# A change to a kernel

A Trainium2 kernel in raw Bass. Each change is traced through the code before it is run; then its result is given, and at the end why.

## The inputs

From the reference program:

~~~python
kernel_name = 'mk_decoder_postln_d4_seqx_r8_ed93b0'
~~~

The reference program's inputs, by name, type and shape:

~~~text
x: float32 [4, 512, 128]
ctx_768: float32 [4, 77, 96]
L0_attn_Wq: float32 [128, 128]
L0_attn_gq: float32 [128]
L0_attn_bq: float32 [128]
L0_attn_Wk: float32 [128, 128]
L0_attn_gk: float32 [128]
L0_attn_bk: float32 [128]
L0_attn_Wv: float32 [128, 128]
L0_attn_gv: float32 [128]
L0_attn_bv: float32 [128]
L0_attn_Wp: float32 [128, 128]
L0_attn_bp: float32 [128]
L0_xattn_Wq: float32 [128, 128]
L0_xattn_bq: float32 [128]
L0_xattn_Wkv: float32 [256, 96]
L0_xattn_bkv: float32 [256]
L0_xattn_Wo: float32 [128, 128]
L0_xattn_bo: float32 [128]
L0_ffn_ln1_weight: float32 [128]
L0_ffn_ln1_bias: float32 [128]
L0_ffn_ln2_weight: float32 [128]
L0_ffn_ln2_bias: float32 [128]
L0_ffn_qkv_weight: float32 [192, 128]
L0_ffn_proj_weight: float32 [128, 128]
L0_ffn_router_weight: float32 [8, 128]
L0_ffn_moe_w1: float32 [8, 128, 256]
L0_ffn_moe_w2: float32 [8, 256, 128]
L1_attn_Win: float32 [128, 128]
L1_attn_b_in: float32 [128]
L1_attn_Wg: float32 [128, 128]
L1_attn_bg: float32 [128]
L1_attn_Wout: float32 [128, 128]
L1_attn_bout: float32 [128]
L1_attn_convw: float32 [128, 3]
L1_attn_convb: float32 [128]
L1_attn_A: float32 [128, 16]
L1_attn_Wb: float32 [128, 16]
L1_attn_bb: float32 [16]
L1_attn_Wc: float32 [128, 16]
L1_attn_bc: float32 [16]
L1_attn_Wdt: float32 [128, 128]
L1_attn_bdt: float32 [128]
L1_xattn_Wq: float32 [128, 128]
L1_xattn_bq: float32 [128]
L1_xattn_Wk: float32 [96, 128]
L1_xattn_bk: float32 [128]
L1_xattn_Wv: float32 [96, 128]
L1_xattn_bv: float32 [128]
L1_xattn_Wo: float32 [128, 128]
L1_xattn_bo: float32 [128]
L1_ffn_ln1_w: float32 [128]
L1_ffn_ln2_w: float32 [128]
L1_ffn_wq: float32 [128, 128]
L1_ffn_wk: float32 [128, 128]
L1_ffn_wv: float32 [128, 128]
L1_ffn_wo: float32 [128, 128]
L1_ffn_gate_w: float32 [8, 128]
L1_ffn_w1: float32 [8, 256, 128]
L1_ffn_w2: float32 [8, 128, 256]
L1_ffn_w3: float32 [8, 256, 128]
L2_attn_w_qkv: float32 [128, 16, 192]
L2_attn_b_qkv: float32 [16, 192]
L2_attn_w_out: float32 [16, 64, 128]
L2_attn_b_out: float32 [128]
L2_xattn_Wq: float32 [128, 512]
L2_xattn_Wk: float32 [96, 512]
L2_xattn_Wv: float32 [96, 512]
L2_xattn_Wout: float32 [512, 128]
L2_xattn_bout: float32 [128]
L2_ffn_g1: float32 [128]
L2_ffn_g2: float32 [128]
L2_ffn_wq: float32 [128, 128]
L2_ffn_wk: float32 [128, 32]
L2_ffn_wv: float32 [128, 32]
L2_ffn_wo: float32 [128, 128]
L2_ffn_gate: float32 [128, 4]
L2_ffn_w1: float32 [4, 128, 384]
L2_ffn_w2: float32 [4, 384, 128]
L2_ffn_w3: float32 [4, 128, 384]
L3_attn_Wq: float32 [128, 128]
L3_attn_Wk: float32 [128, 128]
L3_attn_Wv: float32 [128, 128]
L3_attn_Wr: float32 [128, 128]
L3_xattn_Wq: float32 [128, 1024]
L3_xattn_Wk: float32 [96, 1024]
L3_xattn_Wv: float32 [96, 1024]
L3_xattn_Wo: float32 [1024, 128]
L3_xattn_bo: float32 [128]
L3_xattn_q_down: float32 [128, 32]
L3_xattn_q_up: float32 [32, 1024]
L3_xattn_q_alpha: float32 [1]
L3_xattn_k_down: float32 [96, 32]
L3_xattn_k_up: float32 [32, 1024]
L3_xattn_k_alpha: float32 [1]
L3_xattn_v_down: float32 [96, 32]
L3_xattn_v_up: float32 [32, 1024]
L3_xattn_v_alpha: float32 [1]
L3_xattn_o_down: float32 [1024, 32]
L3_xattn_o_up: float32 [32, 128]
L3_xattn_o_alpha: float32 [1]
L3_xattn_Wk_ipa: float32 [96, 1024]
L3_xattn_Wv_ipa: float32 [96, 1024]
L3_ffn_router_weight: float32 [16, 128]
L3_ffn_e_bias: float32 [16]
L3_ffn_gate_w: float32 [16, 64, 128]
L3_ffn_up_w: float32 [16, 64, 128]
L3_ffn_down_w: float32 [16, 128, 64]
L3_ffn_sh_gate_w: float32 [128, 128]
L3_ffn_sh_up_w: float32 [128, 128]
L3_ffn_sh_down_w: float32 [128, 128]
~~~

## The kernel

This version passes the check below. Parts that the changes do not touch are left out, as marked.

~~~python
import math
from contextlib import ExitStack, contextmanager
from dataclasses import dataclass
import numpy as np
import concourse.bass as bass
from concourse import mybir
F32 = mybir.dt.float32
BF16 = mybir.dt.bfloat16
ALU = mybir.AluOpType
ACT = mybir.ActivationFunctionType
AX = mybir.AxisListType
FIRST, LAST = 0, 12
B, N, D = 4, 512, 128
TOK = B * N
TILES = TOK // 128
QT = N // 128
CTX, CD = 77, 96
# ... lines 18 to 23 left out
AHEAD = {"L0": 8, "L1": 6, "L2": 3, "L3": 16}
RANK = 32
NEG = -1e30
STAGES = ["L0_attn", "L0_xattn", "L0_ffn", "L1_attn", "L1_xattn", "L1_ffn",
# ... lines 28 to 33 left out
def rope_tables(dh):
    inv = 1.0 / 10000.0 ** (np.arange(0, dh, 2, dtype=np.float32) / np.float32(dh))
# ... lines 36 to 61 left out
def pieces(stage, a):
# ... lines 63 to 73 left out
    if stage == "L0_ffn":
        qkv = g("qkv_weight")
        k, v = (np.repeat(qkv[128 + 32 * i:160 + 32 * i].reshape(4, 8, 128), 4, axis=0).reshape(128, 128).T for i in (0, 1))
        return dict(n1w=g("ln1_weight").reshape(-1, 1), n1b=g("ln1_bias").reshape(-1, 1),
                    n2w=g("ln2_weight").reshape(-1, 1), n2b=g("ln2_bias").reshape(-1, 1),
# ... lines 79 to 105 left out
    if stage == "L2_ffn":
        cos, sin = rope_tables(8)
        return dict(n1w=g("g1").reshape(-1, 1), n2w=g("g2").reshape(-1, 1),
                    wq=g("wq"), wqt=half_turn(g("wq"), 8), wk=repeat_heads(g("wk")), wkt=repeat_heads(half_turn(g("wk"), 8)),
                    wv=g("wv"), wo=g("wo"),
                    router=g("gate"), w1=kv_cols(g("w1"), 384), w3=kv_cols(g("w3"), 384),
# ... lines 112 to 125 left out
    return dict(router=g("router_weight").T, ebias=np.broadcast_to(g("e_bias"), (128, 16)),
                w1=np.concatenate([gate, g("sh_gate_w").T], 1), w3=np.concatenate([up, g("sh_up_w").T], 1),
                w2=np.concatenate([rows_tiled(g("down_w").transpose(0, 2, 1).reshape(1024, 128)), g("sh_down_w").T], 1))
# ... lines 129 to 139 left out
def constants():
    i = np.arange(128)
    ident = np.eye(128, dtype=np.float32)
    over = np.where(i[None, :] > i[:, None], np.float32(NEG), np.float32(0))
    before = np.broadcast_to((np.arange(16)[None, :] < np.arange(16)[:, None]).astype(np.float32).reshape(1, 256), (128, 256))
# ... lines 145 to 169 left out
def weights(k, i):
    where, tile = k.where[i], k.W[i % 2]
    get = {n: tile[0:r, c:c + w] for n, (r, c, w) in where.items()}
    def ready(eng):
        eng.wait_ge(k.w_loaded[i], 16)
    return get, ready
def load_weights(k, i):
    if i >= LAST:
# ... lines 178 to 180 left out
def row_means(k, v, s, ST, src, ts, done):
    if done > len(ts):
        v.wait_ge(s("row_means"), done - len(ts))
    for n, t in enumerate(ts):
        v.bn_stats(ST[:, n, :], src[:, t, :]).then_inc(s("row_stats"), 1)
# ... lines 186 to 192 stand in the diff
    on_v, on_a = (0, 1), (2, 3)
    QT_ = range(4)
    k.serial += 1
    with ExitStack() as st, phase(k) as (block, s):
        sb = lambda n, *shape: st.enter_context(nc.sbuf_tensor(f"{n}_{k.serial}", [128, *shape], F32))
        inv, sq, root = (sb(n, TILES) for n in ("inv", "sq", "root"))
        nmr = k.NM
        mean, var = k.MV[:, :, 0], k.MV[:, :, 1]
        mul, add = (sb("mul", TILES), sb("add", TILES)) if again else (k.RS, nmr)
        turned_by_a = (0, 2)
        @block.sync
        def _(sp):
            if store:
                for c in QT_:
                    ts = slice(4 * c, 4 * c + 4)
                    sp.wait_ge(s("norm_v"), 2 * (c + 1))
                    sp.wait_ge(s("norm_a"), 2 * (c + 1))
                    sp.dma_start(k.out[:, ts, :], dst[:, ts, :]).then_inc(k.stored, 16)
                sp.wait_ge(k.stored, 64)
        def turned(eng, c):
            eng.wait_ge(s("turned"), c + 1)
            return k.XT[:, N * c:N * (c + 1)], P[:, c, :]
        @block.vector
        def _(v):
            n = [0]
            def step(ins):
                n[0] += 1
                ins.then_inc(s("small"), 1)
                v.wait_ge(s("small"), n[0])
            def apply(c):
                for t in on_v:
                    t += 4 * c
                    if again or rms:
                        v.tensor_scalar(dst[:, t, :], src[:, t, :], mul[:, t:t + 1], add[:, t:t + 1] if again else None, ALU.mult,
                                        ALU.add if again else ALU.bypass).then_inc(s("norm_v"), 1)
                    else:
                        v.tensor_scalar(dst[:, t, :], src[:, t, :], k.MV[:, t, 0:1], mul[:, t:t + 1],
                                        ALU.subtract, ALU.mult).then_inc(s("norm_v"), 1)
            def copy(c):
                o, i_ = turned(v, c)
                if scale is not None and shift is not None:
                    v.tensor_scalar(o, i_, w[scale], w[shift], ALU.mult, ALU.add).then_inc(s("xt_v"), 1)
                elif scale is not None:
                    v.tensor_scalar(o, i_, w[scale], None, ALU.mult).then_inc(s("xt_v"), 1)
                else:
                    v.tensor_copy(o, i_).then_inc(s("xt_v"), 1)
# ... lines 239 to 246 left out
                v.scalar_tensor_tensor(nmr[:], mean, -1.0, k.RS[:], ALU.mult, ALU.mult).then_inc(s("nmr"), 1)
# ... lines 248 to 254 left out
                v.tensor_tensor(add[:], nmr[:], root[:], ALU.mult).then_inc(s("nmr"), 1)
# ... lines 256 to 267 left out
        def _(a):
            def apply(c):
                for t in on_a:
                    t += 4 * c
                    a.activation(dst[:, t, :], src[:, t, :], ACT.Identity, scale=mul[:, t:t + 1],
                                 bias=0.0 if rms else add[:, t:t + 1]).then_inc(s("norm_a"), 1)
            def copy(c):
                o, i_ = turned(a, c)
                a.activation(o, i_, ACT.Identity, scale=1.0 if scale is None else w[scale],
                             bias=0.0 if shift is None else w[shift]).then_inc(s("xt_a"), 1)
            a.wait_ge(s("inv"), 1)
            a.activation(k.RS[:], inv[:], ACT.Sqrt).then_inc(s("root"), 1)
            if again:
                a.wait_ge(s("inv"), 2)
                a.activation(root[:], sq[:], ACT.Sqrt).then_inc(s("root"), 1)
            if rms:
                a.wait_ge(s("root"), 1)
            else:
                a.wait_ge(s("nmr"), 2 if again else 1)
# ... lines 287 to 289 left out
            apply(1)
            if not store:
                copy(0)
            apply(2)
            apply(3)
            if not store:
                copy(2)
        @block.tensor
        def _(pe):
            if store:
                return
            for c in QT_:
                pe.wait_ge(s("norm_v"), 2 * (c + 1))
                pe.wait_ge(s("norm_a"), 2 * (c + 1))
# ... lines 304 to 318 stand in the diff
def self_attention(k, i, causal, rope, vrep):
    nc, P = k.nc, k.P
    w, w_ready = weights(k, i)
    PAIRS, ROWS = NH // 2, 8 * len(PARTS)
    ITEMS, GROUPS = B * PAIRS, PAIRS // 2
    VH = NH // vrep
    SC = 8 ** -0.5
# ... lines 326 to 329 left out
    with ExitStack() as st, phase(k) as (block, s):
        sb = lambda n, *sh, dt=F32: st.enter_context(nc.sbuf_tensor(f"s{n}_{k.serial}", [128, *sh], dt))
        QA, KA = sb("qa", 2, PAIRS, N, dt=BF16), sb("ka", 2, PAIRS, N, dt=BF16)
        PT, VA = sb("pt", 3, 2, QT, N), sb("va", 2, QT, VH, 32)
# ... lines 334 to 339 left out
        scratch = {x: nc.dram_tensor(f"parts_{x}_{k.serial}", (B * 128, 3 * N), BF16, kind="Internal").ap() for x in "qk"}
# ... lines 341 to 362 left out
        on_a = ("turned", "v")
        number = {}
        for _, _, what, which in order:
# ... lines 366 to 379 left out
        def stacked(eng, x, b):
            y = "kq".index(x)
            eng.wait_ge(s("written_" + x), 16 * (b + 1))
            src = scratch[x][128 * b:128 * (b + 1), :].rearrange("(p j d) (c n) -> j c d p n", p=PAIRS, j=2, c=3)
# ... lines 384 to 407 left out
        def _(pe):
            w_ready(pe)
            taken = {"v": 0, "a": 0}
# ... lines 411 to 510 left out
            def step(ins):
                own[0] += 1
                ins.then_inc(s("own"), 1)
                v.wait_ge(s("own"), own[0])
# ... lines 515 to 641 left out
            def step(ins):
                own[0] += 1
                ins.then_inc(s("own_g"), 1)
                g.wait_ge(s("own_g"), own[0])
# ... lines 646 to 683 left out
def l2_attn(k, i):
    nc, P = k.nc, k.P
    w, w_ready = weights(k, i)
    PAIRS = NH // 2
    ITEMS = B * PAIRS
    SC = 192 ** -0.5
    BANK_S, BANK_T, BANK_O, BANK_Y, BANK_P = 0, 2, 4, 6, 7
    start = [0, 128, 384, 768, 1280]
    with ExitStack() as st, phase(k) as (block, s):
        sb = lambda n, *sh: st.enter_context(nc.sbuf_tensor(f"d_{n}", [128, *sh], F32))
        BT = sb("bt", 4, 2, N)
        E, PT = sb("e", 2, 2, 1280), sb("pt", 2, 2, QT, N)
        QR, KR, RAW, MOVED = sb("qr", 2, N), sb("kr", 2, N), sb("raw", 2, 2, N), sb("moved", 2, 2, N)
        BY_COS, BY_SIN = sb("by_cos", 2, 2, N), sb("by_sin", 2, N)
        VP, OT = sb("vp", 3, QT, 128), sb("ot", 2, N)
# ... lines 699 to 748 left out
            def turn(n, j):
                u = QT - 1 - j
                pe.wait_ge(s("shares"), QT * n + j + 1)
                pe.wait_ge(s("t_out"), 2 * (QT * n + j))
                for h in range(2):
                    for t in range(u + 1):
                        last = pe.transpose(P[:, BANK_T + h, 128 * t:128 * (t + 1)], piece(n, h, u)[:, 128 * t:128 * (t + 1)], k.ident[:])
                last.then_inc(s("turned"), 1)
# ... lines 757 to 838 left out
                v.tensor_tensor(x, x, P[:, BANK_Y, :], ALU.add).then_inc(s("added"), 1)
# ... lines 840 to 857 left out
            def turned(n, j):
                u = QT - 1 - j
                a.wait_ge(s("turned"), QT * n + j + 1)
                if n >= 2:
                    a.wait_ge(s("o"), n - 1)
                for h in range(2):
                    a.activation(PT[:, n % 2, h, 0:u + 1, 128 * u:128 * (u + 1)],
                                 P[:, BANK_T + h, 0:128 * (u + 1)].rearrange("p (t q) -> p t q", q=128), ACT.Copy).then_inc(s("t_out"), 1)
# ... lines 866 to 925 left out
def merge_low_rank(k, i):
    w, w_ready = weights(k, i)
    P = k.P
    with k.nc.sbuf_tensor("al", [128, 4], F32) as al, phase(k) as (block, s):
# ... lines 930 to 948 left out
        def _(v):
            w_ready(v)
            v.tensor_scalar(al[:], w["alpha"], 1.0 / RANK, None, ALU.mult).then_inc(s("al"), 1)
            v.wait_ge(s("al"), 1)
            for n in range(8):
                name, rows = (("wqt", 128), ("wk", CD), ("wv", CD), ("wo", 128))[n // 2]
                v.wait_ge(s("product"), n + 1)
                d = w[name][0:rows, 512 * (n % 2):512 * (n % 2 + 1)]
                v.scalar_tensor_tensor(d, P[0:rows, n, :], al[0:rows, n // 2:n // 2 + 1], d, ALU.mult, ALU.add)
# ... lines 958 to 967 left out
    def per(self):
        return 16 // self.heads
# ... lines 970 to 978 left out
def context_attention(k, i, c):
    nc, P = k.nc, k.P
    w, w_ready = weights(k, i)
    U, UB, H, SC = c.units, c.in_batch, c.heads, c.dh ** -0.5
# ... lines 983 to 1004 left out
    with ExitStack() as st, phase(k) as (block, s):
        sb = lambda n, *sh: st.enter_context(nc.sbuf_tensor(f"x{n}_{k.serial}", [128, *sh], F32))
        ED = 3 if c.narrow else 2
        E, PT, VP = sb("e", ED, 16, CTX), sb("pt", 2, 10, 128), sb("vp", 2, 10, 128)
# ... lines 1009 to 1011 left out
        if c.narrow:
            KT, VT = sb("kt", B * CTX), sb("vt", B * CTX)
            KB, VB, QB = sb("kb", 2, 4, CTX), sb("vb", 2, 16, CTX), sb("qb", 2, N)
        else:
            KT, VT = sb("kt", c.pairs, B * CTX), sb("vt", c.pairs, B * CTX)
# ... lines 1017 to 1019 left out
        outs = ["k"] if c.narrow else [f"k{p}" for p in range(c.pairs)]
        outs += [o.replace("k", "v") for o in outs]
        def turned(e, n):
            t, a, rows, _ = chunks[n]
            if c.narrow:
                return e.rearrange("p h j -> p (h j)")[:, a:a + rows]
            at = 64 * (H * t + 2 * a) if rows == 128 else 1024 + LEFT * (H * t + a)
            return e[:, at:at + rows]
# ... lines 1028 to 1030 left out
        def _(sp):
            load_weights(k, i + 1)
        @block.tensor
        def _(pe):
            w_ready(pe)
            for n, o in enumerate(outs):
# ... lines 1037 to 1040 left out
                dst = P[:, 4 + n % 4, 0:B * CTX]
# ... lines 1042 to 1096 left out
            def turn(n):
                pe.wait_ge(s("t_free"), at[f"turn {n}"])
                pe.wait_ge(s("shares"), n + 1)
                for m, ch in enumerate(chunks):
                    bk, cols = bank(m)
                    last = pe.transpose(P[0:ch[2], bk, cols], turned(PN[:, n % ED], m), k.ident[:])
                last.then_inc(s("t_full"), 1)
            def result(n):
# ... lines 1105 to 1109 left out
                for t in range(c.per):
                    mine = [m for m, ch in enumerate(chunks) if ch[0] == t]
# ... lines 1112 to 1130 left out
        def prepared(eng, n, o):
            kind, p = o[0], int(o[1:] or 0)
            eng.wait_ge(s("prep"), n + 1)
            dst = KT if kind == "k" else VT
            return dst[:] if c.narrow else dst[:, p, :], P[:, 4 + n % 4, 0:B * CTX], w["b" + kind] if c.narrow else None
        @block.scalar
        def _(a):
            w_ready(a)
            for n, o in enumerate(outs):
                if n % 2 == 0:
                    d, src, bias = prepared(a, n, o)
# ... lines 1142 to 1156 left out
            def out_of(dst, which, rows):
                lo, n = which[0], len(which)
                src = P[0:rows, 4:7, :].rearrange("p u j -> p (u j)")[:, 128 * lo:128 * (lo + n)]
# ... lines 1160 to 1169 left out
            def turn(n):
                a.wait_ge(s("t_full"), at[f"turn {n}"] + 1)
                if n >= 2:
                    a.wait_ge(s("y"), n - 1)
                last = out_of(PT[:, n % 2], full, 128)
                if len({chunks[m][2] for m in part}) == 1:
                    last = out_of(PT[:, n % 2], part, chunks[part[0]][2])
                else:
                    for m in part:
                        last = out_of(PT[:, n % 2], [m], chunks[m][2])
                last.then_inc(s("t_free"), 1)
# ... lines 1181 to 1199 left out
        def _(v):
            w_ready(v)
            v.tensor_tensor(k.X[:], k.X[:], w["bo"].unsqueeze(1).to_broadcast([128, TILES, D]), ALU.add).then_inc(s("biased"), 1)
            for n, o in enumerate(outs):
                if n % 2 == 1:
                    d, src, bias = prepared(v, n, o)
                    if bias is None:
                        v.tensor_copy(d, src).then_inc(s("prep_v"), 1)
                    else:
                        v.tensor_scalar(d, src, bias, None, ALU.add).then_inc(s("prep_v"), 1)
# ... lines 1210 to 1235 left out
                    v.tensor_reduce(SM[:, n % 2, g, 8 * f:8 * f + 8], e[:, :, k0:k1], AX.X, ALU.add).then_inc(s("sum"), 1)
# ... lines 1237 to 1242 left out
                v.tensor_tensor(x, x, P[:, 7, 0:128 * c.per], ALU.add).then_inc(s("added"), 1)
# ... lines 1244 to 1258 left out
        def _(g):
# ... lines 1260 to 1263 left out
            def spread(dst, src, b, c0, n, done):
                heads = w["heads"][:, c0:c0 + n].unsqueeze(2).to_broadcast([128, n, CTX])
                g.tensor_tensor(dst[:, b % 2], src[:, CTX * b:CTX * (b + 1)].unsqueeze(1).to_broadcast([128, n, CTX]), heads, ALU.mult).then_inc(done, 1)
            def build_keys(b):
                if b >= 2:
                    if c.narrow:
                        g.wait_ge(s("s_full"), 2 * UB * (b - 1))
                    else:
                        g.wait_ge(s("t_full"), at[f"keys {b - 2}"] + 1)
                if c.narrow:
                    spread(KB, KT, b, NH, 4, s("built_k"))
                    return
                for f in range(2):
                    last = g.tensor_scalar(KB[:, b % 2, :, CTX * f:CTX * (f + 1)], KT[:, :, CTX * b:CTX * (b + 1)], w["heads"][:, f:f + 1], None, ALU.mult)
                last.then_inc(s("built_k"), 1)
            def build_values(b):
                if b >= 2:
                    g.wait_ge(s("t_full"), at[f"values {b - 2}"] + 1)
                if c.narrow:
                    spread(VB, VT, b, 0, NH, s("built_v"))
                    return
                vt = VT[:, :, CTX * b:CTX * (b + 1)]
                vl = VL[:, b % 2].rearrange("p (u j) -> p u j", j=step)
                for f in range(2):
                    half = w["heads"][:, f:f + 1]
                    g.tensor_scalar(VM[:, b % 2, :, 64 * f:64 * f + 64], vt[:, :, 0:64], half, None, ALU.mult)
                    last = g.tensor_scalar(vl[:, :, LEFT * f:LEFT * (f + 1)], vt[:, :, 64:CTX], half, None, ALU.mult)
                last.then_inc(s("built_v"), 1)
            def shares(n):
                g.wait_ge(s("recip"), n + 1)
                over = lambda m, n_: RC[:, n % 2, m].unsqueeze(2).to_broadcast([128, 16, n_])
                e = E[:, n % ED]
                if c.narrow:
                    g.tensor_tensor(e, e, over(0, CTX), ALU.mult).then_inc(s("shares"), 1)
                    return
                if n >= ED:
                    g.wait_ge(s("t_full"), at[f"turn {n - ED}"] + 1)
                p = PN[:, n % ED]
                g.tensor_tensor(p[:, 0:1024].rearrange("p (h j) -> p h j", j=64), e[:, :, 0:64], over(0, 64), ALU.mult)
                rest = p[:, 1024:].rearrange("p (h j) -> p h j", j=LEFT)
                for m, (k0, k1) in enumerate(c.segs):
# ... lines 1305 to 1315 stand in the diff
                shares(n)
                if n % UB == 1 and 0 < n // UB < B - 1:
                    build_values(n // UB + 1)
def l0_attn(k, i):
    nc, P = k.nc, k.P
    w, w_ready = weights(k, i)
    with ExitStack() as st, phase(k) as (block, s):
        sb = lambda n, sh: st.enter_context(nc.sbuf_tensor(n, sh, F32))
        S = [sb(f"l0_{n}", [128, TOK]) for n in "qkv"]
        VT, G, M = sb("l0_vt", [128, TILES, 128]), sb("l0_g", [128, B, 128]), sb("l0_m", [128, B, 128])
# ... lines 1326 to 1329 left out
        def _(sp):
            load_weights(k, i + 1)
        @block.tensor
        def _(pe):
            w_ready(pe)
            for j, n in enumerate(("wq", "wk", "wv")):
                if j == 2:
                    pe.wait_ge(s("sig"), 4)
                for c in range(4):
                    pe.matmul(P[:, bank0[j] + c, :], w[n], k.XT[:, N * c:N * (c + 1)], start=True, stop=True).then_inc(s("proj"), 1)
# ... lines 1340 to 1371 left out
                v.tensor_scalar(col[:, j, 0:1], mv[:, j, 1:2], 1e-5, None, ALU.add).then_inc(s("small"), 1)
# ... lines 1373 to 1377 left out
                v.tensor_scalar(col[:, j, 4:5], mv[:, j, 0:1], col[:, j, 3:4], -1.0, ALU.mult, ALU.mult).then_inc(s("small"), 1)
# ... lines 1379 to 1397 left out
                v.tensor_tensor(x, x, P[:, 4 + b, :], ALU.add).then_inc(s("added"), 1)
# ... lines 1399 to 1401 left out
        def _(a):
            for j in range(3):
                a.wait_ge(s("inv"), j + 1)
                a.activation(col[:, j, 2:3], col[:, j, 1:2], ACT.Sqrt).then_inc(s("root"), 1)
                a.wait_ge(s("affine"), j + 1)
                for c in range(4):
                    a.activation(S[j][:, N * c:N * (c + 1)], P[:, bank0[j] + c, :], ACT.Sigmoid, scale=col[:, j, 3:4],
                                 bias=col[:, j, 5:6]).then_inc(s("sig"), 1)
            a.activation(k.warm[:], k.ones[0:1, 0:1], ACT.Sqrt)
def l0_ffn_attention(k, i):
    nc, P = k.nc, k.P
    w, w_ready = weights(k, i)
    pairs = [(q, t) for q in range(B) for t in range(q + 1)]
    first = [q * (q + 1) // 2 for q in range(B + 1)]
    with ExitStack() as st, phase(k) as (block, s):
        sb = lambda n, sh: st.enter_context(nc.sbuf_tensor(n, sh, F32))
        QKV = sb("f_qkv", [128, 2, B, 384])
        PR, SC, RD = sb("f_pr", [128, len(pairs), 128]), sb("f_sc", [128, 2, len(pairs), NH]), sb("f_rd", [128, B, NH])
# ... lines 1420 to 1422 left out
        def _(sp):
            load_weights(k, i + 1)
# ... lines 1425 to 1480 left out
            def step(ins):
                n[0] += 1
                ins.then_inc(s("step"), 1)
                v.wait_ge(s("step"), n[0])
# ... lines 1485 to 1528 left out
                v.tensor_tensor(tiles(k.Hs), tiles(k.X), P[:, 5, :].rearrange("p (q d) -> p q d", d=128), ALU.add).then_inc(s("added"), 1)
# ... lines 1530 to 1543 left out
def l1_attn(k, i):
    nc, P = k.nc, k.P
    w, w_ready = weights(k, i)
# ... lines 1547 to 1550 left out
    with ExitStack() as st, phase(k) as (block, s):
        sb = lambda n, *sh: st.enter_context(nc.sbuf_tensor(f"m_{n}", [128, *sh], F32))
        XC, CV, XS, Z = sb("xc", B, N + 2), sb("cv", 2, 2, N), sb("xs", B, N), sb("z", B, N)
        AB, RE, DT, DTX = sb("ab", B, N), sb("re", B, N), sb("dt", B, N), sb("dtx", B, N)
        BE, BX, H, HC = sb("be", 2, N), sb("bx", 2, N), sb("h", 2, N), sb("hc", 2, N)
# ... lines 1556 to 1561 left out
        def _(sp):
            load_weights(k, i + 1)
# ... lines 1564 to 1716 left out
        def _(v):
# ... lines 1718 to 1722 left out
            def step(ins):
                own[0] += 1
                ins.then_inc(s("own"), 1)
                v.wait_ge(s("own"), own[0])
# ... lines 1727 to 1760 left out
            def gated(b):
# ... lines 1762 to 1769 left out
                v.tensor_tensor(x, x, P[:, BANK_Y + b % 2, :], ALU.add).then_inc(s("added"), 1)
# ... lines 1771 to 1791 left out
def l3_attn(k, i):
    nc, P = k.nc, k.P
    w, w_ready = weights(k, i)
    SC = 128 ** -0.5
    with ExitStack() as st, phase(k) as (block, s):
        sb = lambda n, sh: st.enter_context(nc.sbuf_tensor(n, sh, F32))
        PK, E, WT = (sb(f"a_{n}", [128, B, QT, 128]) for n in ("pk", "e", "wt"))
# ... lines 1799 to 1802 left out
        def _(sp):
            load_weights(k, i + 1)
# ... lines 1805 to 1831 left out
        def _(a):
            for n in range(2 * B):
                a.wait_ge(s("shifted"), n + 1)
                a.activation(E[:, n % B, :, :], E[:, n % B, :, :], ACT.Exp, scale=SC).then_inc(s("exp"), 1)
            a.activation(k.warm[:], k.ones[0:1, 0:1], ACT.Sqrt)
        @block.vector
        def _(v):
            w_ready(v)
            own = [0]
            def step(ins):
                own[0] += 1
                ins.then_inc(s("step"), 1)
                v.wait_ge(s("step"), own[0])
            over = lambda c: c.unsqueeze(2).to_broadcast([128, QT, 128])
            for j in range(2):
                for b in range(B):
# ... lines 1848 to 1858 left out
                    v.tensor_tensor(E[:, b, :, :], x, over(MX[:, j, b, :]), ALU.add).then_inc(s("shifted"), 1)
                for b in range(B):
                    x = P[:, b, :].rearrange("p (t d) -> p t d", d=128) if j == 0 else PK[:, b, :, :]
                    v.wait_ge(s("exp"), B * j + b + 1)
                    step(v.tensor_reduce(SM[:, j, b, :], E[:, b, :, :], AX.X, ALU.add))
                    step(v.reciprocal(SM[:, j, b, :], SM[:, j, b, :]))
                    step(v.tensor_tensor(WT[:, b, :, :], x, over(SM[:, j, b, :]), ALU.mult))
                    v.tensor_tensor(WT[:, b, :, :], WT[:, b, :, :], E[:, b, :, :], ALU.mult).then_inc(s("weighted"), 1)
            for b in range(B):
                v.wait_ge(s("gk"), b + 1)
                step(v.tensor_copy(GK[:, b:b + 1], P[:, b, 128:129]))
                v.tensor_scalar(WR[:, b, :], w["wr"], GK[:, b:b + 1], None, ALU.mult).then_inc(s("wr"), 1)
# ... lines 1871 to 1873 left out
            for b in range(B):
                v.wait_ge(s("y"), b + 1)
                x = k.X[:, QT * b:QT * (b + 1), :].rearrange("p t d -> p (t d)")
# ... lines 1877 to 1883 stand in the diff
    RING, ALL_U = ahead + 1, 4 * len(units)
    n_up, n_out = [0], [0]
# ... lines 1886 to 1891 stand in the diff
        HT, SG, ST = sb("h", RING, nb, N), sb("g", 2, N), sb("st", 4, 6)
# ... lines 1893 to 1907 stand in the diff
                    if gated:
                        if j >= 2:
                            pe.wait_ge(s("hidden"), j - 1)
                        pe.matmul(P[:, PU + j % 2, :], w["w3"][:, col:col + 128], x, start=True, stop=True).then_inc(s("up"), 1)
            def down(q):
                pe.wait_ge(s("hidden") if gated else s("act"), n_up[q + 1])
# ... lines 1914 to 1946 stand in the diff
            blocks = [(q, f) for q in range(ALL_U) for f in range(len(units[q % U][0]))]
            own, made = [0], [0]
            def hidden():
# ... lines 1950 to 1955 left out
                v.tensor_tensor(HT[:, q % RING, f, :], SG[:, j % 2, :], P[:, PU + j % 2, :], ALU.mult).then_inc(s("hidden"), 1)
            def step(ins):
                own[0] += 1
                ins.then_inc(s("step"), 1)
                if gated and own[0] % steps == 0 and made[0] < n_up[ahead]:
                    hidden()
                v.wait_ge(s("step"), own[0])
# ... lines 1963 to 1993 left out
                step(v.tensor_tensor(t1, t1, t2, ALU.max))
                step(v.tensor_reduce(out, t1, AX.X, ALU.add))
                step(v.tensor_scalar(out, out, top - 0.5, None, ALU.is_lt))
# ... lines 1997 to 2003 stand in the diff
                    w_ready(v)
                    step(v.tensor_tensor(L[:], SCO[:], w["ebias"].unsqueeze(1).to_broadcast([128, TILES, E]), ALU.add))
                    x4 = L[:].rearrange("p t (g e) -> p (t g) e", e=4)
                    sel4 = SEL[:].rearrange("p t (g e) -> p (t g) e", e=4)
                    choose(x4, TILES * 4, 4, 2, sel4)
                    step(v.tensor_tensor(sel4, sel4, x4, ALU.mult))
                    step(v.tensor_reduce(GS[:].rearrange("p t g -> p (t g)"), sel4, AX.X, ALU.add))
                    choose(GS[:], TILES, 4, 2, GM[:])
                    step(v.tensor_tensor(x4, x4, GM[:].rearrange("p t g -> p (t g)").unsqueeze(2).to_broadcast([128, TILES * 4, 4]), ALU.mult))
                    choose(L[:], TILES, E, 4, SEL[:])
                    step(v.tensor_tensor(SEL[:], SEL[:], SCO[:], ALU.mult))
                    step(v.tensor_reduce(c1[:, :, 0], SEL[:], AX.X, ALU.add))
# ... lines 2016 to 2022 stand in the diff
                v.wait_ge(s("exp"), 1)
                if mode == "plain":
                    step(v.tensor_reduce(c1[:, :, 0], SCO[:], AX.X, ALU.add))
                    choose(SCO[:], TILES, E, 2, SEL[:])
                    step(v.tensor_tensor(SEL[:], SEL[:], SCO[:], ALU.mult))
                else:
                    v.wait_ge(s("shifted"), 1)
                    choose(L[:], TILES, E, 2, SEL[:])
                    step(v.tensor_tensor(SEL[:], SEL[:], SCO[:], ALU.mult))
                    step(v.tensor_reduce(c1[:, :, 0], SEL[:], AX.X, ALU.add))
                step(v.reciprocal(c2[:], c1[:]))
# ... lines 2034 to 2044 stand in the diff
                        if e is None:
                            last = v.tensor_tensor(x, x, y, ALU.add)
                        else:
# ... lines 2048 to 2055 stand in the diff
            for q in range(ALL_U + ahead):
                while gated and q < ALL_U and made[0] < n_up[q + 1]:
# ... lines 2058 to 2063 stand in the diff
    return [([128 * (blocks * e + f) for f in range(blocks)],
             [(e, [(f, ALL, w["w2"][:, 128 * (blocks * e + f):128 * (blocks * e + f + 1)]) for f in range(blocks)])]) for e in range(n)]
def l3_units(k, i):
    w, _ = weights(k, i)
    units = [([128 * p], [(2 * p + h, [(0, slice(64 * h, 64 * h + 64), w["w2"][64 * h:64 * h + 64, 128 * p:128 * (p + 1)])]) for h in range(2)])
             for p in range(8)]
    return units + [([1024], [(None, [(0, ALL, w["w2"][:, 1024:1152])])])]
def begin(k, i):
    nc, P = k.nc, k.P
    with phase(k) as (block, s):
        @block.sync
        def _(sp):
            sp.dma_start(k.X[:], k.x_in).then_inc(s("x"), 16)
            load_weights(k, i)
        @block.scalar
        def _(a):
            a.dma_start(k.cst[:], k.const_in).then_inc(s("const"), 16)
            a.dma_start(k.CT[:], k.ctx_in).then_inc(s("ctx"), 16)
            a.wait_ge(s("ctx"), 16)
        @block.gpsimd
        def _(g):
            g.memset(k.ones[:], 1.0)
        @block.tensor
        def _(pe):
            pe.wait_ge(s("x"), 16)
            pe.wait_ge(s("const"), 16)
            for c in range(4):
                for t in range(4):
                    last = pe.transpose(P[:, c, 128 * t:128 * (t + 1)], k.X[:, 4 * c + t, :], k.ident[:])
                last.then_inc(s("turned"), 1)
        @block.vector
        def _(v):
            v.wait_ge(s("const"), 16)
            v.tensor_copy(k.identb[:], k.ident[:])
            for c in range(4):
                v.wait_ge(s("turned"), c + 1)
                v.tensor_copy(k.XT[:, N * c:N * (c + 1)], P[:, c, :])
def build(nc, x, const, ctx, alibi, wd, where, out):
    k = Ctx()
    k.nc, k.x_in, k.const_in, k.ctx_in, k.alibi, k.wd, k.where, k.out, k.serial = nc, x, const, ctx, alibi, wd, where, out, 0
    sb = lambda n, sh, dt=F32: nc.alloc_sbuf_tensor(n, sh, dt)
    k.X, k.XT = sb("X", [128, TILES, D]), sb("XT", [128, TOK])
# ... lines 2106 to 2108 left out
    k.ident, k.before = k.cst[:, 0:128], k.cst[:, 256:512].rearrange("p (i j) -> p i j", j=16)
    k.max_rows, k.rank = k.cst[:, 512:513], k.cst[:, 513:529]
    k.MV, k.RS, k.NM = sb("MV", [128, TILES, 2]), sb("RS", [128, TILES]), sb("NM", [128, TILES])
    k.identb = sb("identb", [128, 128], BF16)
    k.ones, k.warm = sb("ones", [128, 128]), sb("warm", [1, 1])
    k.P = nc.alloc_psum_tensor("P", [128, 8, 512], F32)
    k.pool, k.phases = [[nc.alloc_semaphore(f"count{j}_{n}") for n in range(40)] for j in range(2)], 0
    k.w_loaded = [nc.alloc_semaphore(f"weights_{n}") for n in STAGES]
    k.stored = nc.alloc_semaphore("stored")
    begin(k, FIRST)
    for i in range(FIRST, LAST):
        with ExitStack() as st:
            if STAGES[i] in ("L0_ffn", "L1_ffn", "L2_ffn"):
                k.Hs = st.enter_context(nc.sbuf_tensor(f"Hs{i}", [128, TILES, D], F32))
# ... lines 2123 to 2130 stand in the diff
        l0_attn(k, i)
    elif name == "L0_xattn":
        context_attention(k, i, Context(heads=NH, dh=8))
    elif name == "L0_ffn":
# ... lines 2135 to 2142 stand in the diff
        context_attention(k, i, Context(heads=NH, dh=8, limit=10000.0 * math.sqrt(8.0)))
    elif name == "L1_ffn":
        with nc.sbuf_tensor("NX1", [128, TILES, D], F32) as nx:
# ... lines 2146 to 2153 stand in the diff
        context_attention(k, i, Context(heads=8, dh=64))
    elif name == "L2_ffn":
        eps = 1.1920928955078125e-07
        with nc.sbuf_tensor("NX3", [128, TILES, D], F32) as nx:
# ... lines 2158 to 2172 stand in the diff
    import concourse.bacc as _bacc
    from concourse.bass_utils import run_bass_kernel_spmd as _run
    a = {n: np.asarray(v) for n, v in inputs.items()}
    nc = _bacc.Bacc("TRN2", target_bir_lowering=False, num_devices=1)
# ... lines 2177 to 2182 left out
    for n in STAGES:
# ... lines 2184 to 2195 left out
~~~

## The check

Each version is built for the chip and then run in the instruction-level simulator with its race detector on. The run must end, and the outputs must be finite and agree with the reference within bounds. A version can fail by a data race, a semaphore race, a deadlock, NaN or inf, wrong values, a read of memory that it has not written, or a refusal by the build. The simulator fills memory that was never written with NaN and refuses most reads of bytes that still belong to an earlier tile.

## Change 1, to the kernel above

~~~diff
--- before.py
+++ after.py
@@ -186,7 +186,7 @@
     v.wait_ge(s("row_stats"), done)
     for n, t in enumerate(ts):
         v.bn_aggr(k.MV[:, t, :], ST[:, n, :]).then_inc(s("row_means"), 1)
-def normalise(k, i, src, dst, eps, rms=False, scale=None, shift=None, store=False, again=None, logits=None):
+def normalise(k, i, src, dst, eps, rms=False, scale=None, shift=None, store=False, again=None):
     nc = k.nc
     w, w_ready = weights(k, i)
     P = k.P
@@ -304,15 +304,6 @@
                 for t in QT_:
                     last = pe.transpose(P[:, c, 128 * t:128 * (t + 1)], dst[:, 4 * c + t, :], k.ident[:])
                 last.then_inc(s("turned"), 1)
-            if logits is None:
-                return
-            stage, width = logits
-            wr, ready = weights(k, stage)
-            ready(pe)
-            for c in QT_:
-                pe.wait_ge(s("xt_a" if c in turned_by_a else "xt_v"), c // 2 + 1)
-                for t in range(4 * c, 4 * c + 4):
-                    pe.matmul(P[:, 7, width * t:width * (t + 1)], k.XT[:, 128 * t:128 * (t + 1)], wr["router"], start=True, stop=True)
 def own_rows(k, g, s):
     for t in range(TILES):
         g.tensor_scalar(k.X[:, t, :], k.X[:, t, :], k.MV[:, t, 0:1], k.RS[:, t:t + 1], ALU.subtract, ALU.mult).then_inc(s("x"), 1)
@@ -1305,11 +1296,16 @@
                     k0 = max(k0, 64)
                     last = g.tensor_tensor(rest[:, :, k0 - 64:k1 - 64], e[:, :, k0:k1], over(m, k1 - k0), ALU.mult)
                 last.then_inc(s("shares"), 1)
-            g.wait_ge(s("prep_a"), len(outs) // 2)
-            g.wait_ge(s("prep_v"), len(outs) // 2)
-            for b in range(2):
-                build_keys(b)
-                build_values(b)
+            of_keys = len(outs) // 2
+            g.wait_ge(s("prep_a"), (of_keys + 1) // 2)
+            if of_keys > 1:
+                g.wait_ge(s("prep_v"), of_keys // 2)
+            build_keys(0)
+            g.wait_ge(s("prep_a"), of_keys)
+            g.wait_ge(s("prep_v"), of_keys)
+            build_values(0)
+            build_keys(1)
+            build_values(1)
             for n in range(U):
                 if n % UB == 0 and 0 < n // UB < B - 1:
                     build_keys(n // UB + 1)
@@ -1877,7 +1873,7 @@
                 v.tensor_tensor(x, x, P[:, 4 + b, :], ALU.add).then_inc(s("added"), 1)
                 v.wait_ge(s("added"), b + 1)
                 row_means(k, v, s, ST, k.X, range(QT * b, QT * (b + 1)), QT * (b + 1))
-def experts(k, i, units, gated, func, E, mode, ahead, steps, hidden_in=None):
+def experts(k, i, units, gated, func, E, mode, ahead, steps, norm, hidden_in=None):
     nc, P = k.nc, k.P
     w, w_ready = weights(k, i)
     U, nb = len(units), len(units[0][0])
@@ -1886,6 +1882,10 @@
     for q in range(ALL_U):
         n_up.append(n_up[-1] + len(units[q % U][0]))
         n_out.append(n_out[-1] + len(units[q % U][1]))
+    second = [m == 1 for q in range(ALL_U) for m in range(len(units[q % U][1]))]
+    shared = any(second)
+    def taken(eng, j):
+        eng.wait_ge(s("scaled" if second[j] else "added"), second[:j + 1].count(second[j]))
     k.serial += 1
     with ExitStack() as st, phase(k) as (block, s):
         sb = lambda n, *sh: st.enter_context(nc.sbuf_tensor(f"e_{n}_{k.serial}", [128, *sh], F32))
@@ -1893,15 +1893,42 @@
         L, SCO, SEL = sb("l", TILES, E), sb("sco", TILES, E), sb("sel", TILES, E)
         c1, c2, T1, T2 = sb("c1", TILES, 1), sb("c2", TILES, 1), sb("t1", 1024), sb("t2", 1024)
         GS, GM = sb("gs", TILES, 4), sb("gm", TILES, 4)
+        SUM2, SCALED = (sb("sum2", 2, N), sb("scaled", 2, N)) if shared else (None, None)
         WE = k.WE[:, :, 0:E]
-        PG, PU, PY = 0, 2, 4
+        PG, PU, PY, PT, PL = 0, 2, 4, 4, 6
+        src, dst, eps, rms, scale, shift = norm
+        inv, sq = sb("inv", TILES), sb("sq", TILES)
+        mean, var = k.MV[:, :, 0], k.MV[:, :, 1]
+        on_v, on_a = (0, 1), (2, 3)
+        def turned(eng, c):
+            eng.wait_ge(s("turned"), c + 1)
+            return k.XT[:, N * c:N * (c + 1)], P[:, PT + c, :]
+        def xt_ready(eng, c):
+            eng.wait_ge(s("xt_v" if c % 2 else "xt_a"), c // 2 + 1)
         @block.tensor
         def _(pe):
-            w_ready(pe)
+            def turn(c):
+                pe.wait_ge(s("norm_v"), 2 * (c + 1))
+                pe.wait_ge(s("norm_a"), 2 * (c + 1))
+                for t in range(4):
+                    last = pe.transpose(P[:, PT + c, 128 * t:128 * (t + 1)], dst[:, 4 * c + t, :], k.ident[:])
+                last.then_inc(s("turned"), 1)
+            def logits():
+                for c in range(4):
+                    xt_ready(pe, c)
+                for t in range(TILES):
+                    last = pe.matmul(P[:, PL, E * t:E * (t + 1)], k.XT[:, 128 * t:128 * (t + 1)], w["router"], start=True, stop=True)
+                last.then_inc(s("logits"), 1)
             def up(q):
+                if q == 0:
+                    xt_ready(pe, 0)
                 x = k.XT[:, N * (q // U):N * (q // U + 1)]
                 for f, col in enumerate(units[q % U][0]):
                     j = n_up[q] + f
+                    if j == 2:
+                        turn(2)
+                        turn(3)
+                        logits()
                     if j >= 2:
                         pe.wait_ge(s("act"), j - 1)
                     pe.matmul(P[:, PG + j % 2, :], w["w1"][:, col:col + 128], x, start=True, stop=True).then_inc(s("gate"), 1)
@@ -1914,33 +1941,73 @@
                 for m, (_, parts) in enumerate(units[q % U][1]):
                     j = n_out[q] + m
                     if j >= 2:
-                        pe.wait_ge(s("added"), j - 1)
+                        taken(pe, j - 2)
                     for t in range(4):
                         for n, (blk, rows, w2) in enumerate(parts):
                             last = pe.matmul(P[:, PY + j % 2, 128 * t:128 * (t + 1)], HT[rows, q % RING, blk, 128 * t:128 * (t + 1)], w2,
                                              start=n == 0, stop=n == len(parts) - 1)
                     last.then_inc(s("y"), 1)
+            turn(0)
+            turn(1)
+            w_ready(pe)
             for q in range(ALL_U + ahead):
                 if q < ALL_U:
                     up(q)
                 if q >= ahead:
                     down(q - ahead)
+        per_chunk = sum(second) // 4
+        def sums_before(n):
+            return n - (n + per_chunk - 1) // per_chunk if per_chunk else 0
         def slot_free(eng, q):
             if q >= RING:
                 eng.wait_ge(s("y"), n_out[q - RING + 1])
         @block.scalar
         def _(a):
+            def apply(c):
+                for t in on_a:
+                    t += 4 * c
+                    a.activation(dst[:, t, :], src[:, t, :], ACT.Identity, scale=k.RS[:, t:t + 1],
+                                 bias=0.0 if rms else k.NM[:, t:t + 1]).then_inc(s("norm_a"), 1)
+            def copy(c):
+                o, i_ = turned(a, c)
+                a.activation(o, i_, ACT.Identity, scale=1.0 if scale is None else w[scale],
+                             bias=0.0 if shift is None else w[shift]).then_inc(s("xt_a"), 1)
+            a.wait_ge(s("inv"), 1)
+            a.activation(k.RS[:], inv[:], ACT.Sqrt).then_inc(s("root"), 1)
+            a.wait_ge(s("root" if rms else "nmr"), 1)
+            w_ready(a)
+            apply(0)
+            apply(1)
+            copy(0)
+            apply(2)
+            apply(3)
+            copy(2)
             a.wait_ge(s("shifted"), 1)
             a.activation(SCO[:], L[:], ACT.Sigmoid if mode == "groups" else ACT.Exp).then_inc(s("exp"), 1)
-            for q in range(ALL_U):
-                if not gated:
+            def scaled(q):
+                c, j, n = q // U, n_out[q] + 1, second[:n_out[q] + 1].count(True)
+                if q == 0:
+                    a.wait_ge(s("chosen"), 1)
+                a.wait_ge(s("y"), j + 1)
+                if q % U == 0 and c >= 2:
+                    a.wait_ge(s("both"), c - 1)
+                elif q % U and n >= 2:
+                    a.wait_ge(s("sum2"), sums_before(n - 1))
+                for t in range(4):
+                    dst = SUM2[:, c % 2, 128 * t:128 * (t + 1)] if q % U == 0 else SCALED[:, n % 2, 128 * t:128 * (t + 1)]
+                    last = a.activation(dst, P[:, PY + j % 2, 128 * t:128 * (t + 1)], ACT.Copy, scale=k.WE[:, 4 * c + t, units[q % U][1][1][0]:units[q % U][1][1][0] + 1])
+                last.then_inc(s("scaled"), 1)
+            for q in range(ALL_U + ahead):
+                if not gated and q < ALL_U:
                     slot_free(a, q)
-                for f in range(len(units[q % U][0])):
+                for f in range(len(units[q % U][0]) if q < ALL_U else 0):
                     j = n_up[q] + f
                     a.wait_ge(s("gate"), j + 1)
                     if gated and j >= 2:
                         a.wait_ge(s("hidden"), j - 1)
                     a.activation(SG[:, j % 2, :] if gated else HT[:, q % RING, f, :], P[:, PG + j % 2, :], func).then_inc(s("act"), 1)
+                if q >= ahead and len(units[(q - ahead) % U][1]) == 2:
+                    scaled(q - ahead)
             a.activation(k.warm[:], k.ones[0:1, 0:1], ACT.Sqrt)
         @block.vector
         def _(v):
@@ -1997,7 +2064,7 @@
             def per(c, n=E):
                 return c.to_broadcast([128, TILES, n])
             def routed():
-                lg = P[:, 7, 0:TILES * E].rearrange("p (t e) -> p t e", e=E)
+                lg = P[:, PL, 0:TILES * E].rearrange("p (t e) -> p t e", e=E)
                 if mode == "groups":
                     v.tensor_copy(L[:], lg).then_inc(s("shifted"), 1)
                     v.wait_ge(s("exp"), 1)
@@ -2016,7 +2083,8 @@
                     step(v.tensor_scalar(c1[:], c1[:], 1e-20, None, ALU.add))
                     step(v.reciprocal(c1[:], c1[:]))
                     step(v.tensor_scalar(c1[:], c1[:], 2.5, None, ALU.mult))
-                    step(v.tensor_tensor(WE, SEL[:], per(c1[:]), ALU.mult))
+                    v.tensor_tensor(WE, SEL[:], per(c1[:]), ALU.mult).then_inc(s("chosen"), 1)
+                    v.wait_ge(s("chosen"), 1)
                     return
                 step(v.tensor_reduce(c1[:, :, 0], lg, AX.X, ALU.max))
                 v.tensor_tensor(L[:], lg, per(c1[:]), ALU.subtract).then_inc(s("shifted"), 1)
@@ -2034,11 +2102,12 @@
                 step(v.tensor_tensor(WE, SEL[:], per(c2[:]), ALU.mult))
             def out(q):
                 c = q // U
-                for m, (e, _) in enumerate(units[q % U][1]):
-                    j = n_out[q] + m
+                for e, _ in units[q % U][1][0:1]:
+                    j = n_out[q]
+                    mine = second[:j].count(False)
                     v.wait_ge(s("y"), j + 1)
-                    if j:
-                        v.wait_ge(s("added"), j)
+                    if mine:
+                        v.wait_ge(s("added"), mine)
                     for t in range(4):
                         x = k.X[:, 4 * c + t, :]
                         y = P[:, PY + j % 2, 128 * t:128 * (t + 1)]
@@ -2048,8 +2117,50 @@
                             last = v.scalar_tensor_tensor(x, y, k.WE[:, 4 * c + t, e:e + 1], x, ALU.mult, ALU.add)
                     last.then_inc(s("added"), 1)
                 if q % U == U - 1:
-                    v.wait_ge(s("added"), n_out[q + 1])
+                    v.wait_ge(s("added"), second[:n_out[q + 1]].count(False))
+                    if shared:
+                        x = k.X[:, 4 * c:4 * c + 4, :].rearrange("p t d -> p (t d)")
+                        v.wait_ge(s("sum2"), (c + 1) * (per_chunk - 1))
+                        v.tensor_tensor(x, x, SUM2[:, c % 2, :], ALU.add).then_inc(s("both"), 1)
+                        v.wait_ge(s("both"), c + 1)
                     row_means(k, v, s, ST, k.X, range(4 * c, 4 * c + 4), 4 * (c + 1))
+            def apply(c):
+                for t in on_v:
+                    t += 4 * c
+                    if rms:
+                        v.tensor_scalar(dst[:, t, :], src[:, t, :], k.RS[:, t:t + 1], None, ALU.mult).then_inc(s("norm_v"), 1)
+                    else:
+                        v.tensor_scalar(dst[:, t, :], src[:, t, :], k.MV[:, t, 0:1], k.RS[:, t:t + 1],
+                                        ALU.subtract, ALU.mult).then_inc(s("norm_v"), 1)
+            def copy(c):
+                o, i_ = turned(v, c)
+                if scale is not None and shift is not None:
+                    v.tensor_scalar(o, i_, w[scale], w[shift], ALU.mult, ALU.add).then_inc(s("xt_v"), 1)
+                elif scale is not None:
+                    v.tensor_scalar(o, i_, w[scale], None, ALU.mult).then_inc(s("xt_v"), 1)
+                else:
+                    v.tensor_copy(o, i_).then_inc(s("xt_v"), 1)
+            if rms:
+                v.tensor_tensor(sq[:], mean, mean, ALU.mult).then_inc(s("small"), 1)
+                v.wait_ge(s("small"), 1)
+                v.scalar_tensor_tensor(inv[:], sq[:], eps, var, ALU.add, ALU.add).then_inc(s("small"), 1)
+                v.wait_ge(s("small"), 2)
+            else:
+                v.tensor_scalar(inv[:], var, eps, None, ALU.add).then_inc(s("small"), 1)
+                v.wait_ge(s("small"), 1)
+            v.reciprocal(inv[:], inv[:]).then_inc(s("inv"), 1)
+            v.wait_ge(s("root"), 1)
+            if not rms:
+                v.scalar_tensor_tensor(k.NM[:], mean, -1.0, k.RS[:], ALU.mult, ALU.mult).then_inc(s("nmr"), 1)
+            w_ready(v)
+            apply(0)
+            apply(1)
+            apply(2)
+            copy(1)
+            apply(3)
+            copy(3)
+            v.wait_ge(s("norm_v"), 8)
+            v.wait_ge(s("logits"), 1)
             routed()
             if hidden_in is not None:
                 step(v.tensor_tensor(k.X[:], k.X[:], hidden_in[:], ALU.add))
@@ -2058,6 +2169,20 @@
                     hidden()
                 if q >= ahead:
                     out(q - ahead)
+        @block.gpsimd
+        def _(g):
+            n = 0
+            for q in range(ALL_U if shared else 0):
+                c = q // U
+                if len(units[q % U][1]) < 2:
+                    continue
+                n += 1
+                if q % U == 0:
+                    continue
+                g.wait_ge(s("scaled"), n)
+                if q % U > 1:
+                    g.wait_ge(s("sum2"), sums_before(n - 1))
+                g.tensor_tensor(SUM2[:, c % 2, :], SUM2[:, c % 2, :], SCALED[:, (n - 1) % 2, :], ALU.add).then_inc(s("sum2"), 1)
 ALL = slice(0, 128)
 def expert_units(k, i, n, blocks):
     w, _ = weights(k, i)
@@ -2123,8 +2248,8 @@
             if "ffn" in STAGES[i]:
                 k.WE = st.enter_context(nc.sbuf_tensor(f"WE{i}", [128, TILES, 16], F32))
             run_stage(k, i, STAGES[i])
-            if not STAGES[i].endswith("xattn") or STAGES[i] == "L3_xattn":
-                normalise(k, i, k.X, k.X, 1e-5, store=i == LAST - 1, logits=(i + 1, 16) if STAGES[i] == "L3_xattn" else None)
+            if not STAGES[i].endswith("xattn"):
+                normalise(k, i, k.X, k.X, 1e-5, store=i == LAST - 1)
 def run_stage(k, i, name):
     nc = k.nc
     if name == "L0_attn":
@@ -2135,8 +2260,8 @@
         with nc.sbuf_tensor("NX0", [128, TILES, D], F32) as nx:
             normalise(k, i, k.X, nx, 1e-5, scale="n1w", shift="n1b", again=1e-5)
             l0_ffn_attention(k, i)
-            normalise(k, i, k.Hs, nx, 1e-5, scale="n2w", shift="n2b", logits=(i, 8))
-        experts(k, i, expert_units(k, i, 8, 2), False, ACT.Gelu_apprx_tanh, 8, "plain", AHEAD["L0"], 4, hidden_in=k.Hs)
+            experts(k, i, expert_units(k, i, 8, 2), False, ACT.Gelu_apprx_tanh, 8, "plain", AHEAD["L0"], 4,
+                    (k.Hs, nx, 1e-5, False, "n2w", "n2b"), hidden_in=k.Hs)
     elif name == "L1_attn":
         l1_attn(k, i)
     elif name == "L1_xattn":
@@ -2146,8 +2271,8 @@
             normalise(k, i, k.X, nx, 1e-5, scale="n1w", again=1e-5)
         self_attention(k, i, causal=False, rope=False, vrep=1)
         with nc.sbuf_tensor("NX2", [128, TILES, D], F32) as nx:
-            normalise(k, i, k.Hs, nx, 1e-5, rms=True, scale="n2w", logits=(i, 8))
-        experts(k, i, expert_units(k, i, 8, 2), True, ACT.Silu, 8, "shares", AHEAD["L1"], 4, hidden_in=k.Hs)
+            experts(k, i, expert_units(k, i, 8, 2), True, ACT.Silu, 8, "shares", AHEAD["L1"], 4,
+                    (k.Hs, nx, 1e-5, True, "n2w", None), hidden_in=k.Hs)
     elif name == "L2_attn":
         l2_attn(k, i)
     elif name == "L2_xattn":
@@ -2158,15 +2283,15 @@
             normalise(k, i, k.X, nx, 1e-5, scale="n1w", again=eps)
         self_attention(k, i, causal=True, rope=True, vrep=4)
         with nc.sbuf_tensor("NX4", [128, TILES, D], F32) as nx:
-            normalise(k, i, k.Hs, nx, eps, rms=True, scale="n2w", logits=(i, 4))
-        experts(k, i, expert_units(k, i, 4, 3), True, ACT.Silu, 4, "shares", AHEAD["L2"], 4, hidden_in=k.Hs)
+            experts(k, i, expert_units(k, i, 4, 3), True, ACT.Silu, 4, "shares", AHEAD["L2"], 4,
+                    (k.Hs, nx, eps, True, "n2w", None), hidden_in=k.Hs)
     elif name == "L3_attn":
         l3_attn(k, i)
     elif name == "L3_xattn":
         merge_low_rank(k, i)
         context_attention(k, i, Context(heads=NH, dh=64, segs=((0, CTX - IPA), (CTX - IPA, CTX))))
     else:
-        experts(k, i, l3_units(k, i), True, ACT.Silu, 16, "groups", AHEAD["L3"], 3)
+        experts(k, i, l3_units(k, i), True, ACT.Silu, 16, "groups", AHEAD["L3"], 3, (k.X, k.X, 1e-5, False, None, None))
 def tokens_down(x):
     return np.ascontiguousarray(x.reshape(TILES, 128, D).transpose(1, 0, 2).reshape(128, TILES * D))
 def kernel(**inputs):
~~~

### Trace

1. The hunks in order.
   - `normalise` loses `logits` and its router matmuls into bank 7.
   - `context_attention` splits the gpsimd waits on `prep_a`/`prep_v` around `build_keys(0)`.
   - `experts` gains `norm`, the list `second` and the flag `shared`, the helper `taken`, the buffers `SUM2`, `SCALED`, `inv`, `sq`, and the banks `PT=4`, `PL=6`.
   - Its PE block gains `turn` and `logits`; its scalar block gains the normalisation and `scaled`; its vector block gains the normalisation and an `out` for the first output only. A gpsimd block is new.
   - `routed` reads bank `PL`, and its WE write now raises `chosen`.
   - Callers drop the separate second normalise, keep `nx` open over `experts`, and drop the L3_xattn normalise.

2. Prep split. Outs are keys first, then values; even n goes to scalar, odd n to vector. Narrow: `of_keys`=1, and key n=0 raises `prep_a`=1. The gate is (1+1)//2=1, with no vector wait needed. For four pairs, keys n=0..3 give two scalar and two vector; the gates are (5)//2=2 and 2. The later gates equal the old `len(outs)//2`. Could KT be incomplete at `build_keys(0)`? No: each engine handles n in ascending order, so those counts cover exactly the keys. VT is written meanwhile, but `build_keys` reads only KT. Lines 1260 to 1263 are left out; the printed builders do not change order among themselves.

3. Removed `logits`. No caller still passes it: L0, L1 and L2 call `experts` with a `norm` tuple, and `build` calls `normalise(k, i, k.X, k.X, 1e-5, store=...)`. L3_xattn no longer normalises, but L3_ffn passes `(k.X, k.X, 1e-5, False, None, None)`, the same in-place formula. Its router is now `w["router"]` of stage i itself, which is what `(i + 1, 16)` meant. The normalisation therefore happens once.

4. Statistics. Rms: sq = mean², then `inv` = sq+eps+var, with waits at small 1 and 2, then the reciprocal raises `inv`. Scalar waits for it and writes RS, raising `root`. Scalar rereads its own RS only after `root` (rms) or `nmr`, and `nmr` follows vector's `root` wait. The DVE page's warning that a drain does not protect a dependent read is met by these waits. The bias read of NM follows `nmr`.

5. Deadlock in the prologue? PE: `turn(0)` needs norm_v 2 and norm_a 2; `turn(1)` needs 4 and 4. Both engines run `apply(0)`, `apply(1)` first. Scalar `copy(0)` needs turned 1. PE `up(0)` waits xt_a 1, and j=0 and j=1 are then issued, which have no act wait. At j=2 it calls `turn(2)` (6 and 6): vector does `apply(2)` before `copy(1)`, scalar after `copy(0)`. `turn(3)` needs 8 and 8, reached after `copy(1)` (turned 2, already given). `copy(2)` and `copy(3)` need turned 3 and 4. `logits` needs xt_a 2 and xt_v 2. Only then does j=2 wait for act 1, which scalar reaches after `shifted`, which vector reaches after `logits`. L2 has three columns per unit, so j=2 falls inside q=0; L3 meets it at q=2. No cycle appears.

6. Banks. Transposes fill 4..7. Logits write bank 6, which scalar `copy(2)` reads; PE waits xt_a 2 for c=2, so the read has ended. `down(0)` writes bank 4, which `copy(0)` reads; it comes after up(ahead) with ahead at least 3, hence after all four copies. Vector reads bank 6 for routing, and PE never returns there. Gate uses 0,1 and up 2,3. The logits span 16*16=256 columns and each slice is a complete start/stop group, so bits cleared across the bank hurt nothing.

7. In-place X for L3. Does `out` touch X while a transpose or scalar's apply still runs? Vector waits `logits`; PE raised it after the turns, which waited norm_a 8 and norm_v 8. PE matmuls complete in program order by the TensorE page. Closed by `v.wait_ge(s("logits"), 1)`. For L0..L2, Hs is only read, and `nx` is the destination while still allocated.

8. L3 output counts. U=9, with 17 outputs a chunk; the second of each of eight units is True, so per_chunk=8. Order j: 0 F, 1 T, ... 15 T, 16 F, 17 F, 18 T. PE at j=2 waits `taken(0)`: added 1. At j=3: scaled 1. At j=18: `taken(16)`, added = count False in 0..16 = 9, the shared unit. Each bank's previous reader is named, whichever engine it was. In `out`, `mine` is the number of Falses before j, so its wait meets the preceding increment.

9. `SCALED` slots. Scalar index n is global. n=1 goes to slot 1, n=2 to slot 0, n=3 to slot 1 after sum2 >= sums_before(2)=2-1=1, which is the sum of n=1. n=9 (chunk 1, second unit): sums_before(8)=8-1=7, covering index 7 in the same slot. n=31: sums_before(30)=30-4=26, the sums through index 29. Gpsimd takes (n-1)%2 after its increment, the same slot, and waits scaled >= n. For q%U>1 it waits for its preceding sum. For q%U==1 it reads SUM2 written by scalar, covered by that scaled count.

10. `SUM2` reuse. Chunk 2 writes slot 0 after both >= 1, the vector add of chunk 0. Vector waits sum2 >= (c+1)*7: 7, 14, 21, 28, and seven sums per chunk exist. It also waits added = 9(c+1), then `both`, then `row_means`. MV is overwritten only after the prologue's reads on the same queue and long waits.

11. Steady-state cycle? At q=16 scalar does act(16), needing hidden 15, then `scaled(0)`, needing chosen and y 2. PE does up(16) then down(0), with j=0 and 1 unblocked. Vector does hidden(16) then out(0). At q=17 PE's j=2 waits added 1 from out(0), j=3 waits scaled 1; both come from iteration 16. At q=34, scaled(18) with c=2 waits both 1, raised in vector's iteration 24. At the tail, scalar runs to ALL_U+ahead-1 with an empty act loop. It drains.

12. Weight reads: `chosen` guards WE for scalar's first scaled, and the queue order covers the rest. WE's self-wait serves vector's `out`. `w_ready` stands on PE, scalar and vector before `w[...]`. With one `step` fewer, `hidden` may be issued fewer times in routing, but the while loop catches up.

13. New operands: gpsimd adds only SBUF tensors; scalar reads PSUM and writes fp32 SBUF. `e_inv`, `e_sq`, `e_sum2`, `e_scaled` are new names under a fresh serial. About twenty-five semaphore names are printed in the phase, under 40. Growth is 8 KiB (NX, or the two L3 buffers) plus 128 bytes, with no total available.

14. Forecast: nothing found breaks. The riskiest new access is the three-engine SUM2/SCALED rotation, closed by `a.wait_ge(s("sum2"), sums_before(n - 1))` and `a.wait_ge(s("both"), c - 1)`. What remains open is space and the left-out lines. A pass is expected.

Verdict before the run: it passes the check (chance of passing: 86 in 100).

### Result

The version passed the check.

## Why change 1 passed

A near version deadlocked:

~~~text
DeadlockException: Deadlock detected!
simulate(): machine quiescent with 20 timeline(s) still parked — deadlock:
  Core 0: PE waits for ACT, ACT waits for PE.
  Core 0: PE is stuck at I-22163 (Matmult, kernel.py:1930): count1_6 (Sem146) is 0 and must be >= 1. ACT I-22621 (Activation, kernel.py:2008) would add 1
~~~

From that version to this one:

~~~diff
--- before.py
+++ after.py
@@ -1926,4 +1926,8 @@
                 for f, col in enumerate(units[q % U][0]):
                     j = n_up[q] + f
+                    if j == 2:
+                        turn(2)
+                        turn(3)
+                        logits()
                     if j >= 2:
                         pe.wait_ge(s("act"), j - 1)
@@ -1950,8 +1954,4 @@
                 if q < ALL_U:
                     up(q)
-                if q == 0:
-                    turn(2)
-                    turn(3)
-                    logits()
                 if q >= ahead:
                     down(q - ahead)
@@ -2183,5 +2183,5 @@
                 if q % U > 1:
                     g.wait_ge(s("sum2"), sums_before(n - 1))
-                g.tensor_tensor(SUM2[:, c % 2, :], SUM2[:, c % 2, :], SCALED[:, n % 2, :], ALU.add).then_inc(s("sum2"), 1)
+                g.tensor_tensor(SUM2[:, c % 2, :], SUM2[:, c % 2, :], SCALED[:, (n - 1) % 2, :], ALU.add).then_inc(s("sum2"), 1)
 ALL = slice(0, 128)
 def expert_units(k, i, n, blocks):
~~~

The easiest place to break is PE's first wait on `act`. Scalar raises `act` only after `a.wait_ge(s("shifted"), 1)`; vector raises `shifted` only after `v.wait_ge(s("logits"), 1)`; PE itself raises `logits`. So PE must issue `logits()` before it waits on `act`. This version does: at `if j == 2:` it runs `turn(2)`, `turn(3)`, `logits()`, ahead of `if j >= 2`.

The near version ran them after `up(0)` returned. With two columns a unit, `up(0)` ends at j=1 and never waits on `act`. With `expert_units(k, i, 4, 3)` it reaches j=2 inside `up(0)` and waits for `act` 1. The message shows this: PE stuck at a Matmult on a semaphore at 0 that must be >= 1, which an ACT Activation would raise. Scalar does not even reach `shifted` there: it stops at `copy(2)`, which waits for `turned` 3 from the unissued `turn(2)`, and that is the message's "ACT waits for PE". The message names neither `act` nor the stage; L2_ffn is likely, being the printed call with three columns. The rule comes from the code's own waits.

The near diff also corrects the slot. Scalar's n in `scaled` counts earlier second outputs, from 0; gpsimd's n is already incremented, so `(n - 1) % 2` matches it and `n % 2` picked the other slot. `SCALED` exists only with `shared`, which L3_ffn sets, so that fault was likely not reached (not run).

On a chip. No chip run of this version is shown, and a pass in the simulator leaves that open.

The trace in hindsight. The forecast was right. Step 5 decided it: it put the transposes and logits before "j=2 wait for act 1" and saw that with three columns "j=2 falls inside q=0", which is exactly the near version's hang. Step 9 closed the other corrected line: with scalar's zero-based n, n=9 uses slot 1 after 8-1=7 sums, and n=31 waits 30-4=26; gpsimd's (n-1)%2 is the same slot.

The counts of 25 semaphore names, 9 first outputs and 7 sums a chunk recount correctly.

Step 13 left space open, and step 2 rested partly on left-out lines; the pass settles both for this check.

To carry over. When work that feeds another engine is folded into a pipelined loop, find the first trip on which the producer waits for an increment that the other engine raises only after that work, for every unit width the callers pass, and check that the feeding work is issued before that wait.
